# A change to a kernel

A Trainium2 kernel in raw Bass. Each change is traced through the code before it is run; then its result is given, and at the end why.

## The inputs

From the reference program:

~~~python
kernel_name = 'mk_vit_tower_d1_tok_img4096_r4_4be77d'
~~~

The reference program's inputs, by name, type and shape:

~~~text
x: float32 [64, 64, 64, 2]
L0_tok_A_abslog: float32 [64, 64]
L0_tok_A_phase: float32 [64, 64]
L0_attn_Wqkv: float32 [1024, 1088]
L0_attn_Wo: float32 [1024, 1024]
L0_ffn_A_w: float32 [512, 1024]
L0_ffn_B_w: float32 [1024, 512]
L0_ffn_Wq_w: float32 [16, 1024]
L0_ffn_keys: float32 [64, 16]
~~~

## The kernel

This version passes the check below. Parts that the changes do not touch are left out, as marked.

~~~python
import math
from contextlib import ExitStack
import numpy as np
import concourse.bass as bass
from concourse import mybir
F32 = mybir.dt.float32
F16 = mybir.dt.float16
I32 = mybir.dt.int32
# ... lines 9 to 15 stand in the diff
HEADS, DH = 32, 32
NE, RANK, TOPK, RDIM = 64, 8, 16, 16
BOT = NE * RANK
KT = HID // P
ZT = BOT // P
WO_PARTS = 4
TILES = BATCH * SEQ // P
# ... lines 23 to 25 left out
HALF = 512
NQ, NA, NB = 4, 16, 16
TK = NA + NB + NQ
HC = 4
CHUNKS = SEQ // HC
A_COLS, Q_COLS, B_COLS = slice(0, NA), slice(NA, NA + NQ), slice(NA + NQ, TK)
# ... lines 32 to 52 left out
BANK_OF = {user: bank for bank, users in BANKS.items() for user, _ in users}
# ... lines 54 to 60 left out
def wait(eng, sem, value):
    if isinstance(value, int) and value <= 0:
        return
    eng.wait_ge(sem, value)
# ... lines 65 to 72 left out
def vit_layer(nc, x, abslog, phase, wqkv, wo, aw, bw, wq, keys,
              ident_c, alibi_c, times_c, out):
    ctx = ExitStack()
    with ctx:
        def sb(name, shape, dt=F32):
            return ctx.enter_context(nc.sbuf_tensor(name, shape, dt))
        def sem(name):
            return ctx.enter_context(nc.semaphore(name))
        h_dram = nc.dram_tensor("h_rows", [BATCH * SEQ, HID], F32, kind="Internal").ap()
        QKV = HID + 2 * DH
        wqkv_s = sb("wqkv_s", [P, 2, KT, QKV], F16)
        wa_s = sb("wa_s", [P, 2, KT, BOT], F16)
        wr_s = sb("wr_s", [P, 2, KT, NE], F16)
        wb_s = sb("wb_s", [P, 2, ZT, HID], F16)
        wo_s = sb("wo_s", [P, 2, KT, HID], F16)
        stage = sb("stage", [P, KT * QKV])
        stage_a = wb_s[:, :, :, :].rearrange("p s k n -> p (s k n)").bitcast(F32)
        ident = sb("ident", [P, P])
        scales = sb("scales", [P, 5, 8])
# ... lines 92 to 94 left out
        RW, QW, AW, OW, BW = range(5)
# ... lines 96 to 98 left out
        def take(cols, dt=F32, rows=P):
            at = top[0]
            n = cols if dt == F32 else (cols + 1) // 2
            top[0] += n
            assert top[0] <= ARENA, top[0]
            v = arena[0:rows, at:at + n]
            return v if dt == F32 else v.bitcast(dt)
        al_s, ph_s = take(MODES, rows=SEQ), take(MODES, rows=SEQ)
        xin = [take(HC * 2 * MODES, rows=BATCH) for _ in range(2)]
        aT, phT = take(SEQ), take(SEQ)
        g4 = take(9 * SEQ).rearrange("p (k h) -> p k h", k=9)
        units = take(2 * SEQ).rearrange("p (m h) -> p m h", m=2)
        times = take(2 * TK).rearrange("p (v k) -> p v k", v=2)
        quarter = take(2)
        vtab = [take(SEQ * TK).rearrange("p (h k) -> p h k", k=TK) for _ in range(2)]
        gtab = [take(SEQ * NQ).rearrange("p (h q) -> p h q", q=NQ) for _ in range(2)]
        RW_ = NA * NB
        DW_ = NQ * BATCH
        at_parts = top[0]
# ... lines 118 to 123 stand in the diff
        top[0] = 0
        h_in = take(HID)
        h_res = take(HID)
        h_mid = [take(HID) for _ in range(2)]
        xn1, xn2 = h_in, take(HID)
        x_rows = take(2 * HID, F16)
        x1T = take(2 * HID, F16).rearrange("p (s k t) -> p s k t", s=2, k=KT)
        x2T = take(2 * HID, F16).rearrange("p (s k t) -> p s k t", s=2, k=KT)
        attT = take(2 * HID, F16).rearrange("p (s k t) -> p s k t", s=2, k=KT)
        qT = take(2 * HID, F16).rearrange("p (s g t) -> p s g t", s=2, g=KT)
        z_rows = take(2 * BOT, F16)
        zT = take(2 * BOT, F16).rearrange("p (s k t) -> p s k t", s=2, k=ZT)
        HP = HEADS * SEQ // 2
        p_rows = stage[:, 2 * HP * 2:2 * HP * 3].bitcast(F16).rearrange("t (p s w) -> t p s w", p=2, s=2)
        pT = stage[:, 2 * HP * 3:2 * HP * 4].bitcast(F16).rearrange("w (p s u t) -> w p s u t", p=2, s=2, t=P)
        k_rep = take(4 * DH)
        k_blk = take(2 * 2 * 4 * SEQ, F16).rearrange("p (s b j k) -> p s b j k", s=2, b=2, j=4)
        v_rows = take(2 * 2 * DH)
        v_blk = [take(2 * 2 * 2 * DH, F16).rearrange("p (s w) -> p s w", s=2) for _ in range(2)]
        probs = take(HEADS * SEQ)
        alibi = take(HEADS * SEQ)
        nmax, ssum, srec = take(HEADS), take(HEADS), take(HEADS)
        zg = take(BOT)
        bn = take(24).rearrange("p (l k) -> p l k", l=2)
        mv = take(4).rearrange("p (l k) -> p l k", l=2)
        rs = take(16).rearrange("p (l k) -> p l k", l=2)
        half_neg = take(1)
        r_sc, r_w1, r_w2, r_sel, r_exp, r_gate = (take(NE) for _ in range(6))
        m8a, m8b = take(8), take(8)
# ... lines 153 to 158 stand in the diff
        const_in = sem("const_in")
        tab_in = sem("tab_in")
        x_in = [sem(f"x_in{n}") for n in range(2)]
        k_stored = [sem(f"k_stored{n}") for n in range(2)]
        wqkv_in, wo_in, a_in, b_in = sem("wqkv_in"), sem("wo_in"), sem("a_in"), sem("b_in")
        poles_T = sem("poles_T")
        dve_steps = sem("dve_steps")
        poles_copied = sem("poles_copied")
        exponent_ready = sem("exponent_ready")
# ... lines 168 to 177 left out
        d_parts_ready = sem("d_parts_ready")
        r_ready = sem("r_ready")
        d_ready = sem("d_ready")
# ... lines 181 to 190 stand in the diff
        prep_hi = sem("prep_hi")
        prep_free = sem("prep_free")
# ... lines 193 to 227 left out
        def take_bank(eng, user, i):
            wait(eng, free[BANK_OF[user]], uses_before(user, i))
        def phase1_over(eng):
            eng.wait_ge(krow_ready, SEQ)
            for b in range(2):
                eng.wait_ge(k_stored[b], 64 * CHUNKS // 2)
        def apart(eng):
            eng.sem_inc(passed)
        block = ctx.enter_context(nc.Block())
        @block.sync
        def _(sp):
            for dst, src in ((ident[:, :], ident_c), (al_s, abslog), (ph_s, phase)):
                sp.dma_start(dst, src).then_inc(const_in, 16)
            sp.dma_start(times, times_c).then_inc(tab_in, 16)
            sp.dma_start(keys_s[0:NE, :], keys).then_inc(const_in, 16)
            sp.dma_start(wq_s, wq).then_inc(const_in, 16)
            x_v = x.rearrange("c h n t -> c (h n t)")
            def load_x(n, buf):
                w = HC * 2 * MODES
                sp.dma_start(xin[buf], x_v[:, bass.ds(n * w, w)]).then_inc(x_in[buf], 16)
            load_x(0, 0)
            load_x(1, 1)
            sp.dma_start(stage[:, :].rearrange("p (k n) -> p k n", k=KT),
                         wqkv.rearrange("(k p) n -> p k n", p=P)).then_inc(wqkv_in, 16)
            sp.dma_start(stage_a.rearrange("p (m k) -> p m k", m=ZT),
                         aw.rearrange("(m p) k -> p m k", p=P)).then_inc(a_in, 16)
# ... lines 254 to 267 stand in the diff
                store_k(n - 1, (n - 1) % 2)
            with sp.Fori(3, 3 + KT // 2) as j:
                for b in range(2):
# ... lines 271 to 274 left out
                    sp.dma_start(stage[:, bass.ds((n - 6) * HID, HID)],
                                 wo[bass.ds((n - 6) * P, P), :]).then_inc(wo_in, 16)
# ... lines 277 to 280 left out
            def load(dst, tile, done):
                sp.dma_start(dst, h_dram[bass.ds(tile * P, P), :]).then_inc(done, 16)
# ... lines 283 to 287 left out
            def step(i, odd, on):
# ... lines 289 to 330 left out
                if on("ffn"):
# ... lines 332 to 334 left out
                    apart(sp)
                    sp.dma_start(out[bass.ds((i - 2) * P, P), :], h_mid[odd]).then_inc(out_stored, 16)
# ... lines 337 to 339 left out
        def _(pe):
            eye = ident[:, :]
            pe.wait_ge(const_in, 16 * 5)
            for src, at in ((al_s, 0), (ph_s, 1)):
                for half in range(2):
                    mm = pe.matmul(ps[half * 64:half * 64 + 64, at, 0:SEQ], src, ident[0:SEQ, 0:SEQ],
                                   start=True, stop=True)
            mm.then_inc(poles_T, 1)
            pe.matmul(ps[0:RDIM, 2, 0:NE], keys_s[0:NE, :], ident[0:NE, 0:NE],
                      start=True, stop=True).then_inc(keys_T, 1)
            pe.wait_ge(keys_Ts, 1)
            for k in range(KT):
                mm = pe.matmul(ps[:, 3, k * NE:(k + 1) * NE], wq_s[:, k * P:(k + 1) * P], keysT_s[:, :],
# ... lines 353 to 358 stand in the diff
                apart(pe)
                v = xin[b].rearrange("c (h n t) -> c h t n", h=HC, t=2)
                for t in range(2):
                    for h in range(HC):
                        for half in range(2):
                            mm = pe.matmul(ps[half * 64:half * 64 + 64, b, (t * HC + h) * 64:(t * HC + h + 1) * 64],
                                           v[:, h, t, :], ident[0:BATCH, 0:BATCH], start=True, stop=True)
                mm.then_inc(xT_ready, 1)
# ... lines 367 to 381 stand in the diff
            chunk_turn(3, 1, 1)
            with pe.Fori(1, CHUNKS // 2 - 1) as j:
                for b in range(2):
                    chunk_contract(2 * j + b, b)
                    chunk_turn(2 * j + b + 2, j + 1, b)
# ... lines 387 to 392 stand in the diff
                if n in (0, KT):
                    pe.wait_ge(wscale, w + 1)
                if KT <= n < KT + 4:
                    take_bank(pe, f"s_{n % 4}", 1)
                wait(pe, prep_free, n - 3)
                for m in range(4):
                    mm = pe.transpose(bank[f"sc{n % 4}"][:, m * P:(m + 1) * P],
                                      src[:, 4 * part + m, g * P:(g + 1) * P], eye)
                mm.then_inc(prep_full, 1)
# ... lines 402 to 405 left out
            def product(dst, xt, w, ktiles, cols):
                return product_part(dst, xt, w, ktiles, cols, 0, ktiles)
            def product_part(dst, xt, w, ktiles, cols, k0, k1):
                for k in range(k0, k1):
                    for n, (s, ws) in enumerate(PASSES):
                        mm = pe.matmul(dst, xt[:, s, k, :], w[:, ws, k, cols],
                                       start=(k == 0 and n == 0), stop=(k == ktiles - 1 and n == 2))
                return mm
            def fill(user, i, mm):
                mm.then_inc(full[BANK_OF[user]], 1)
            def q_tiles(user, m0, m1):
                for m in range(m0, m1):
                    for k in range(KT):
                        for n, (s, ws) in enumerate(PASSES):
                            mm = pe.matmul(bank[BANK_OF[user]][:, (m % 4) * P:(m % 4 + 1) * P],
# ... lines 421 to 423 left out
            def scores(i, p):
# ... lines 425 to 430 left out
                for g in range(4):
                    for m, (s, ks) in enumerate(PASSES):
                        for r in range(2):
                            rows = slice(r * 64, (r + 1) * 64)
                            for b in range(2):
                                mm = pe.matmul(bank[f"sc{2 * p + r}"][b * 64:(b + 1) * 64, g * P:(g + 1) * P],
# ... lines 437 to 441 left out
            def attend(i, p, odd):
# ... lines 443 to 445 left out
                take_bank(pe, f"a_{p}", i)
                att = bank[BANK_OF[f"a_{p}"]].rearrange("p (c b t) -> p c b t", c=4, b=2)
                for b in range(2):
                    for m, (s, vs) in enumerate(PASSES):
                        for r in range(2):
                            mm = pe.matmul(att[r * 64:(r + 1) * 64, :, b, :],
# ... lines 452 to 454 left out
                fill(f"a_{p}", i, mm)
            def step(i, odd, on):
                if isinstance(i, int) and i == 0:
                    pe.wait_ge(wqkv_lo, KT)
                    pe.wait_ge(router_lo, 1)
                    pe.wait_ge(blocks_zero, 1)
                preparing = isinstance(i, int) and i == 1
                if on("attn"):
# ... lines 463 to 468 stand in the diff
                        if m == 3:
                            fill("q_0", i, mm)
                        if preparing:
                            prepare(KT + m)
                    wait(pe, keys_copied, i + 1)
                    take_bank(pe, "kT", i)
                    fill("kT", i, pe.transpose(bank["small"][:, 0:P], k_rep, eye))
                    take_bank(pe, "q_1", i)
                    q_tiles("q_1", 4, 6)
                    if preparing:
# ... lines 479 to 481 left out
                if preparing:
# ... lines 483 to 485 left out
                if on("ffn"):
                    wait(pe, x2_turned, 16 * (i - 1))
                    take_bank(pe, "r", i)
# ... lines 489 to 494 stand in the diff
                if on("proj"):
                    attend(i, 0, odd)
                    attend(i, 1, odd)
                if on("ffn"):
                    fill("z", i, product_part(bank["wide0"], x2T, wa_s, KT, slice(0, BOT), 2, KT))
                if on("proj"):
                    if isinstance(i, int) and i == 1:
                        pe.wait_ge(wo_lo, WO_PARTS)
                    emptied(pe, "a_1", i)
                    take_bank(pe, "o_0", i)
                    fill("o_0", i, product(bank["wide1"], attT, wo_s, KT, slice(0, HALF)))
                    take_bank(pe, "o_1", i)
                    fill("o_1", i, product(bank["wide2"], attT, wo_s, KT, slice(HALF, HID)))
                if on("ffn"):
                    wait(pe, z_turned, 16 * (i - 1))
                    take_bank(pe, "f_0", i)
                    fill("f_0", i, product(bank["wide0"], zT, wb_s, ZT, slice(0, HALF)))
                    take_bank(pe, "f_1", i)
                    fill("f_1", i, product(bank["sc3"], zT, wb_s, ZT, slice(HALF, HID)))
            steps(pe, step)
        @block.scalar
        def _(act):
# ... lines 517 to 522 stand in the diff
            act.wait_ge(quarter_set, 2)
            act.wait_ge(turn_ready, 1)
            for v, rows, cols, sign in ((0, im, A_COLS, -1), (0, im, Q_COLS, 1),
                                        (1, re, slice(0, NA + NQ), -1), (1, every, B_COLS, 1)):
                act.activation(vtab[v][rows, :, cols], turn[rows, :, cols], ACT.Sin,
                               scale=sign * TURN).then_inc(sin_done, 1)
            act.wait_ge(turn_ready, 2)
            for v, rows, cols, sign in ((0, re, slice(0, NA + NQ), 1), (0, every, B_COLS, 1),
                                        (1, im, A_COLS, -1), (1, im, Q_COLS, 1)):
                bias = quarter[rows, 0:1] if sign == 1 else quarter[rows, 1:2]
# ... lines 533 to 546 stand in the diff
                chunk(2 + b, 1, b)
                if b == 0:
                    act.wait_ge(wscale, QW + 1)
                for k in range(b * KT // 2, (b + 1) * KT // 2):
                    act.activation(wqkv_s[:, 0, k, :], stage[:, k * QKV:(k + 1) * QKV], cp,
                                   scale=scales[:, QW, 4:5]).then_inc(wqkv_hi, 1)
# ... lines 553 to 555 left out
            def prepare(n):
                w, g, part = PREPS[n]
                act.wait_ge(prep_full, n + 1)
                act.activation(ffn_weight(w)[1][:, 0, g, part * HALF:(part + 1) * HALF], bank[f"sc{n % 4}"], cp,
                               scale=scales[:, w, 4:5]).then_inc(prep_hi, 1)
            def split_wo(m):
                n = KT // WO_PARTS
                act.activation(wo_s[:, 0, m * n:(m + 1) * n, :],
                               stage[:, m * n * HID:(m + 1) * n * HID].rearrange("p (k n) -> p k n", n=HID), cp,
                               scale=scales[:, OW, 4:5]).then_inc(wo_hi, 1)
            act.wait_ge(wscale, AW + 1)
# ... lines 567 to 569 left out
            def hi(user, i, dst, done):
                filled(act, user, i)
                act.activation(dst, bank[BANK_OF[user]], cp).then_inc(done, 1)
            def halves(t, k0, nk):
                return t[:, 0, k0:k0 + nk, :].rearrange("p k t -> p (k t)")
            def step(i, odd, on):
                preparing = isinstance(i, int) and i == 1
                if on("ffn"):
                    wait(act, xn2_ready, i - 1)
                    wait(act, x1_turned, 16 * (min(i + 1, TILES) if isinstance(i, int) else i + 1))
                    act.activation(x_rows[:, 0:HID], xn2, cp).then_inc(x2_hi, 1)
                if on("attn"):
                    filled(act, "kv", i)
                    act.activation(k_rep.rearrange("p (j d) -> p j d", j=4),
                                   bank["small"][:, 0:DH].unsqueeze(1).broadcast_to([P, 4, DH]),
                                   cp).then_inc(keys_copied, 1)
# ... lines 586 to 595 left out
                    if isinstance(i, int) and i == 0:
                        act.wait_ge(wscale, OW + 1)
# ... lines 598 to 606 left out
                    act.activation(v_blk[odd][:, 0, :], v_rows, cp).then_inc(v_hi, 1)
# ... lines 608 to 616 left out
                if on("next"):
# ... lines 618 to 622 left out
                    act.activation(x_rows[:, 0:HID], xn1, cp).then_inc(x1_hi, 1)
# ... lines 624 to 637 left out
                if on("ffn"):
                    emptied(act, "z", i)
                    wait(act, z_turned, 16 * (i - 2))
                    act.activation(z_rows[:, 0:BOT], zg, cp).then_inc(z_hi, 1)
                if on("attn"):
                    exps(1)
                    if isinstance(i, int) and i == 0:
                        act.wait_ge(wo_lo, WO_PARTS)
                    for p in range(2):
                        wait(act, probs_ready, 2 * i + p + 1)
                        wait(act, probs_turned[p], 16 * i)
                        act.activation(p_rows[:, p, 0, :], probs[:, p * HP:(p + 1) * HP], cp).then_inc(probs_hi, 1)
            steps(act, step)
        @block.gpsimd
        def _(pool):
            def link(ins, n):
                ins.then_inc(pool_steps, 1)
# ... lines 655 to 668 stand in the diff
            pool.wait_ge(sin_done, 8)
            pool.tensor_tensor(re, vtab[0][:, :, one], etab[:, :, one], ALU.mult).then_inc(pole_read, 1)
# ... lines 671 to 677 stand in the diff
            link(pool.tensor_tensor(t4, re, phT, ALU.mult), 2)
            pool.tensor_tensor(gre, t0, t1, ALU.add)
            link(pool.tensor_tensor(gim, t3, t4, ALU.subtract), 3)
# ... lines 681 to 683 left out
            def chunk(n, b):
                wait(pool, r_parts_ready, n + 1)
                pool.tensor_tensor(r_full[b], r_full[b], r_term, ALU.add).then_inc(r_ready, 1)
                wait(pool, d_parts_ready, n + 1)
# ... lines 688 to 698 stand in the diff
            pool.memset(half_neg, -0.5).then_inc(blocks_zero, 1)
            pool.wait_ge(blocks_zero, 1)
            def rstd(l, n):
                done, v, base = rsd[l], rs[:, l, :], 6 * (n)
                wait(pool, mv_ready[l], n + 1)
                apart(pool)
# ... lines 705 to 712 left out
                apart(pool)
                pool.tensor_scalar(v[:, 4:5], v[:, 3:4], -0.5, 1.5, ALU.mult, ALU.add).then_inc(done, 1)
                pool.wait_ge(done, base + 5)
                pool.tensor_tensor(v[:, 5:6], v[:, 1:2], v[:, 4:5], ALU.mult).then_inc(done, 1)
# ... lines 717 to 728 stand in the diff
            cnt = [0]
            def link(ins):
                cnt[0] += 1
                ins.then_inc(dve_steps, 1)
                dve.wait_ge(dve_steps, cnt[0])
            def wrap(dst, src, n_):
                link(dve.tensor_scalar(n_, src, 1 / (2 * math.pi), ROUND, ALU.mult, ALU.add))
                link(dve.tensor_scalar(n_, n_, ROUND, None, ALU.subtract))
                link(dve.scalar_tensor_tensor(dst, n_, -TWO_PI_HI, src, ALU.mult, ALU.add))
                link(dve.scalar_tensor_tensor(dst, n_, -TWO_PI_LO, dst, ALU.mult, ALU.add))
            dve.wait_ge(poles_T, 1)
# ... lines 740 to 745 stand in the diff
            link(dve.tensor_scalar(p_hi, p_hi, ROUND_13, None, ALU.subtract))
            for m, power in ((0, NB), (1, NA * NB)):
                link(dve.tensor_scalar(units[:, m, :], p_hi, float(power), None, ALU.mult))
            link(dve.scalar_tensor_tensor(p_lo, p_hi, -TWO_PI_HI, phT, ALU.mult, ALU.add))
            link(dve.scalar_tensor_tensor(p_lo, p_hi, -TWO_PI_LO, p_lo, ALU.mult, ALU.add))
            link(dve.tensor_scalar(p_lo, p_lo, 1 / (2 * math.pi), None, ALU.mult))
            link(dve.tensor_tensor(p_sum, p_hi, p_lo, ALU.add))
            whole = g4[:, 4:6, :]
            link(dve.tensor_scalar(whole, units, ROUND, ROUND, ALU.add, ALU.subtract))
# ... lines 755 to 761 stand in the diff
                                        times[:, 1, cols].unsqueeze(1).broadcast_to([P, SEQ, w]), ALU.mult)
                link(ins)
            link(dve.tensor_scalar(turn_abs, turn, ROUND, ROUND, ALU.add, ALU.subtract))
            dve.tensor_tensor(turn, turn, turn_abs, ALU.subtract).then_inc(turn_ready, 1)
            dve.wait_ge(turn_ready, 1)
            dve.tensor_scalar(turn_abs.bitcast(I32), turn.bitcast(I32), 0x7FFFFFFF, None,
# ... lines 768 to 775 stand in the diff
                link(dve.reciprocal(scales[:, w, 3:4], scales[:, w, 2:3]))
# ... lines 777 to 796 stand in the diff
            tmp = [turn[:, :, v * NQ:(v + 1) * NQ] for v in range(2)]
            dve.tensor_tensor(gtab[0], s1, grb, ALU.mult)
            dve.tensor_tensor(tmp[0], s2, gib, ALU.mult)
            dve.tensor_tensor(gtab[1], s2, grb, ALU.mult)
            link(dve.tensor_tensor(tmp[1], s1, gib, ALU.mult))
# ... lines 802 to 817 stand in the diff
                                             xs.unsqueeze(2).broadcast_to([P, HC, NQ, BATCH]),
                                             gtab[v][:, hs, :].unsqueeze(3).broadcast_to([P, HC, NQ, BATCH]), ALU.mult)
                wait(dve, r_ready, n)
                r_product(r_term, 1)
                wait(dve, k_ready, HC * (n - 1))
                r_product(r_full[b], 0).then_inc(r_parts_ready, 1)
                wait(dve, xT_ready, n + 1)
                d_product(d_full[b], 0)
                wait(dve, d_ready, n)
# ... lines 827 to 837 stand in the diff
                    chunk(2 * j + b, b)
                    wait(dve, wqkv_hi, 2 * j + b - 3)
                    k = bass.ds(2 * j + b - 4, 1)
                    dve.scalar_tensor_tensor(
                        wqkv_s[:, 1, k, :], stage[:, :].rearrange("p (k n) -> p k n", k=KT)[:, k, :],
                        scales[:, QW, 4:5], wqkv_s[:, 0, k, :], ALU.mult, ALU.subtract).then_inc(wqkv_lo, 1)
# ... lines 844 to 846 left out
            dve.wait_ge(a_in, 16)
            weight_max(AW, stage_a)
# ... lines 849 to 855 stand in the diff
                w, g, part = PREPS[n]
                cols, dst = slice(part * HALF, (part + 1) * HALF), ffn_weight(w)[1]
                dve.wait_ge(prep_hi, n + 1)
                dve.scalar_tensor_tensor(dst[:, 1, g, cols], bank[f"sc{n % 4}"], scales[:, w, 4:5],
                                         dst[:, 0, g, cols], ALU.mult, ALU.subtract).then_inc(prep_free, 1)
            for n in range(KT):
                prepare(n)
            link(dve.scalar_tensor_tensor(c_score, inv[QW], SOFT_SCALE, inv[QW], ALU.mult, ALU.mult))
            phase1_over(dve)
            def lo(user, i, t, k0, nk, done, count):
                wait(dve, done, count)
                dve.tensor_tensor(t[:, 1, k0:k0 + nk, :].rearrange("p k t -> p (k t)"), bank[BANK_OF[user]],
                                  t[:, 0, k0:k0 + nk, :].rearrange("p k t -> p (k t)"),
                                  ALU.subtract).then_inc(free[BANK_OF[user]], 1)
            def norm_stats(l, src, n):
                for k in range(2):
                    dve.bn_stats(bn[:, l, 6 * k:6 * k + 6], src[:, k * HALF:(k + 1) * HALF]).then_inc(stats1, 1)
# ... lines 873 to 875 left out
            def normalise(l, src, dst, n, done):
                wait(dve, rsd[l], 6 * (n + 1))
                dve.tensor_scalar(dst, src, mv[:, l, 0:1], rs[:, l, 5:6], ALU.subtract, ALU.mult).then_inc(done, 1)
            def split_wo(m):
# ... lines 880 to 882 left out
                dve.scalar_tensor_tensor(wo_s[:, 1, m * n:(m + 1) * n, :].rearrange("p k n -> p (k n)"),
                                         stage[:, cols], scales[:, OW, 4:5],
                                         wo_s[:, 0, m * n:(m + 1) * n, :].rearrange("p k n -> p (k n)"),
                                         ALU.mult, ALU.subtract).then_inc(wo_lo, 1)
            def step(i, odd, on):
                if on("ffn"):
                    wait(dve, x2_hi, i - 1)
                    dve.tensor_tensor(x_rows[:, HID:2 * HID], xn2, x_rows[:, 0:HID], ALU.subtract).then_inc(x2_lo, 1)
# ... lines 891 to 893 left out
                if on("attn"):
                    lo("q_0", i, qT, 0, 4, q_hi, 2 * i + 1)
                    wait(dve, keys_hi, i + 1)
                    for j in range(4):
                        rows = slice(j * 32, j * 32 + 32)
                        ins = dve.tensor_tensor(k_blk[rows, 1, :, j, :],
# ... lines 900 to 903 left out
                    dve.tensor_tensor(v_blk[odd][:, 1, :], v_rows, v_blk[odd][:, 0, :], ALU.subtract).then_inc(v_lo, 1)
# ... lines 905 to 917 left out
                if on("ffn"):
# ... lines 919 to 921 left out
                    dve.tensor_scalar(r_sc, bank["small"][:, 0:NE], inv[RW], None, ALU.mult).then_inc(free["small"], 1)
# ... lines 923 to 936 left out
                    dve.tensor_scalar(r_exp, r_sc, m8a[:, 0:1], None, ALU.subtract).then_inc(route, 1)
# ... lines 938 to 948 left out
                def row_max(n):
                    emptied(dve, f"s_{2 * n + 1}", i)
                    hh = slice(n * 16, (n + 1) * 16)
                    dve.tensor_reduce(nmax[:, hh], p3[:, hh, :], AX, ALU.max, negate=True).then_inc(max_ready, 1)
# ... lines 953 to 973 left out
                if on("next"):
                    wait(dve, x1_hi, i + 2)
                    dve.tensor_tensor(x_rows[:, HID:2 * HID], xn1, x_rows[:, 0:HID], ALU.subtract).then_inc(x1_lo, 1)
                if on("ffn"):
                    wait(dve, z_hi, i - 1)
                    dve.tensor_tensor(z_rows[:, BOT:2 * BOT], zg, z_rows[:, 0:BOT], ALU.subtract).then_inc(z_lo, 1)
# ... lines 980 to 987 left out
                def low_probs(n):
                    wait(dve, probs_hi, 2 * i + n + 1)
                    dve.tensor_tensor(p_rows[:, n, 1, :], probs[:, n * HP:(n + 1) * HP], p_rows[:, n, 0, :],
                                      ALU.subtract).then_inc(probs_lo, 1)
# ... lines 992 to 1014 left out
                if on("proj"):
                    middle(1)
                    wait(dve, stats2, 2 * i)
                    apart(dve)
# ... lines 1019 to 1023 left out
                if on("ffn"):
                    result(0)
                    result(1)
# ... lines 1027 to 1040 stand in the diff
    base = 2.0 ** (-2.0 ** (-(math.log2(n) - 3)))
    return (base ** np.arange(1, n + 1, dtype=np.float64)).astype(np.float32)
def _constants():
    ident = np.eye(P, dtype=np.float32)
    pos = np.arange(SEQ)
    bias = _slopes(HEADS)[None, :, None] * (pos[None, None, :] - pos[:, None, None]).astype(np.float32)
    bias = np.where(pos[None, None, :] <= pos[:, None, None], bias, np.float32(-1e30)).astype(np.float32)
    alibi = np.concatenate([bias, bias]).reshape(P, HEADS * SEQ)
    powers = np.zeros((2, TK), np.float32)
    for cols, unit in ((A_COLS, NB), (Q_COLS, NA * NB), (B_COLS, 1)):
        powers[1, cols] = np.arange(cols.stop - cols.start)
        powers[0, cols] = unit * powers[1, cols]
    times = np.ascontiguousarray(np.broadcast_to(powers.reshape(-1), (P, 2 * TK)))
    return {"ident": ident, "alibi": alibi, "times": times}
# ... lines 1055 to 1069 left out
~~~

## The check

Each version is built for the chip and then run in the instruction-level simulator with its race detector on. The run must end, and the outputs must be finite and agree with the reference within bounds. A version can fail by a data race, a semaphore race, a deadlock, NaN or inf, wrong values, a read of memory that it has not written, or a refusal by the build. The simulator fills memory that was never written with NaN and refuses most reads of bytes that still belong to an earlier tile.

## Change 1, to the kernel above

~~~diff
--- before.py
+++ after.py
@@ -9,7 +9,6 @@
 ALU = mybir.AluOpType
 ACT = mybir.ActivationFunctionType
 AX = mybir.AxisListType.X
-RMAX = bass.bass_isa.ReduceOp.max
 P = 128
 BATCH, SEQ, HID = 64, 64, 1024
 MODES = 64
@@ -118,6 +117,7 @@
         r_full, d_full = ([take(HC * RW_) for _ in range(2)] for _ in range(2))
         r_term, d_term = take(HC * RW_), take(HC * DW_)
         krow = [take(HC * HALF) for _ in range(2)]
+        router = take(KT * NE)
         wq_s = krow[1][0:RDIM, 0:HID]
         top[0] = at_parts
         turn, turn_abs, etab = (take(SEQ * TK).rearrange("p (h k) -> p h k", k=TK) for _ in range(3))
@@ -153,6 +153,8 @@
         r_one = take(4)
         ps = ctx.enter_context(nc.psum_tensor("ps", [P, 8, HALF], F32))
         bank = {name: ps[:, n, :] for n, name in enumerate(BANKS)}
+        k_bank = [ps[:, 2 + e, :] for e in range(2)]
+        alpha = [ps[:, 4 + 2 * v:6 + 2 * v, :].rearrange("p b (h k) -> p (b h) k", k=NA) for v in range(2)]
         full = {b: sem(f"{b}_full") for b in BANKS}
         free = {b: sem(f"{b}_free") for b in BANKS}
         passed = sem("passed")
@@ -181,10 +183,11 @@
         k_ready = sem("k_ready")
         krow_ready = sem("krow_ready")
         wmax = sem("wmax")
-        wmax_all = sem("wmax_all")
+        wmax_spread = sem("wmax_spread")
         wscale = sem("wscale")
         wqkv_hi, wqkv_lo = sem("wqkv_hi"), sem("wqkv_lo")
         wo_hi, wo_lo = sem("wo_hi"), sem("wo_lo")
+        router_out = sem("router_out")
         router_filled, router_hi, router_lo = sem("router_filled"), sem("router_hi"), sem("router_lo")
         pool_steps = sem("pool_steps")
         prep_full = sem("prep_full")
@@ -254,14 +257,14 @@
             def next_x(n, b):
                 wait(sp, xT_ready, n + 1)
                 load_x(n + 2, b)
-            k_v = h_dram.rearrange("(c h) (qh ql r) -> ql c h qh r", h=SEQ, ql=2, r=RW_)
+            k_v = h_dram.rearrange("(c h) t -> h c t", h=SEQ)
             def store_k(n, b):
-                wait(sp, krow_ready, HC * (n + 1))
-                src = krow[b].rearrange("p (h q r) -> p h q r", h=HC, q=2)
-                for ql in range(2):
-                    for qh in range(2):
-                        sp.dma_start(k_v[ql, :, bass.ds(n * HC, HC), qh, :],
-                                     src[ql * BATCH:(ql + 1) * BATCH, :, qh, :]).then_inc(k_stored[b], 16)
+                for s in range(2):
+                    wait(sp, krow_ready, HC * n + 2 * s + 2)
+                    for j in range(2):
+                        apart(sp)
+                        sp.dma_start(k_v[bass.ds(n * HC + 2 * s + j, 1)].rearrange("h c t -> (h c) t"),
+                                     krow[b][j * BATCH:(j + 1) * BATCH, s * HID:(s + 1) * HID]).then_inc(k_stored[b], 16)
             next_x(0, 0)
             for n in range(1, 6):
                 next_x(n, n % 2)
@@ -353,6 +356,9 @@
                                start=True, stop=True)
             mm.then_inc(router_filled, 1)
             pe.wait_ge(poles_copied, 2)
+            def spread_max(w, to):
+                pe.wait_ge(wmax, w + 1)
+                pe.matmul(to, scales[:, w, 0:1].broadcast_to([P, P]), eye, start=True, stop=True).then_inc(wmax_spread, 1)
             def chunk_turn(n, j, b):
                 pe.wait_ge(x_in[b], 16 * (j + 1))
                 wait(pe, d_parts_ready, n - 1)
@@ -367,15 +373,22 @@
             def chunk_contract(n, b):
                 wait(pe, r_ready, n + 1)
                 wait(pe, d_ready, n + 1)
-                for h in range(HC):
-                    wait(pe, krow_ready, HC * (n - 1) + h + 1)
-                    for q in range(2):
-                        mm = pe.matmul(ps[:, 4 + h, q * RW_:(q + 1) * RW_],
-                                       d_full[b][:, h * DW_ + q * P:h * DW_ + (q + 1) * P],
-                                       r_full[b][:, h * RW_:(h + 1) * RW_], start=True, stop=True)
-                    mm.then_inc(k_ready, 1)
+                for s in range(2):
+                    for e in range(2):
+                        wait(pe, krow_ready, HC * n + 2 * s + e - 1)
+                        for q in (2 * e, 2 * e + 1):
+                            for j in range(2):
+                                h = 2 * s + j
+                                mm = pe.matmul(k_bank[e][j * 64:(j + 1) * 64, (q % 2) * RW_:(q % 2 + 1) * RW_],
+                                               d_full[b][:, h * DW_ + q * BATCH:h * DW_ + (q + 1) * BATCH],
+                                               r_full[b][:, h * RW_:(h + 1) * RW_], start=True, stop=True)
+                        mm.then_inc(k_ready, 1)
             for b in range(2):
                 chunk_turn(b, 0, b)
+            spread_max(RW, ps[:, 2, 0:P])
+            pe.wait_ge(router_out, 1)
+            spread_max(QW, ps[:, 3, 0:P])
+            pe.wait_ge(wscale, QW + 1)
             chunk_contract(0, 0)
             chunk_turn(2, 1, 0)
             chunk_contract(1, 1)
@@ -387,6 +400,7 @@
             for b in range(2):
                 chunk_contract(CHUNKS - 2 + b, b)
             pe.wait_ge(krow_ready, SEQ)
+            spread_max(AW, bank["sc3"][:, 0:P])
             def prepare(n):
                 w, g, part = PREPS[n]
                 src, _ = ffn_weight(w)
@@ -463,6 +477,11 @@
                     wait(pe, x1_turned, 16 * (i + 1))
                     take_bank(pe, "kv", i)
                     fill("kv", i, product(bank["small"][:, 0:2 * DH], x1T, wqkv_s, KT, slice(HID, QKV)))
+                    if isinstance(i, int) and i == 0:
+                        spread_max(OW, bank["sc3"][:, 0:P])
+                    if preparing:
+                        take_bank(pe, "s_3", i)
+                        spread_max(BW, bank["sc3"][:, 0:P])
                     take_bank(pe, "q_0", i)
                     for m in range(4):
                         mm = q_tiles("q_0", m, m + 1)
@@ -489,6 +508,8 @@
                     fill("r", i, product(bank["small"][:, 0:NE], x2T, wr_s, KT, slice(0, NE)))
                     take_bank(pe, "z", i)
                     product_part(bank["wide0"], x2T, wa_s, KT, slice(0, BOT), 0, 2)
+                if isinstance(i, int) and i == 0:
+                    pe.wait_ge(wscale, OW + 1)
                 if on("attn"):
                     scores(i, 0)
                     scores(i, 1)
@@ -517,6 +538,8 @@
             cp = ACT.Copy
             act.wait_ge(keys_T, 1)
             act.activation(keysT_s[:, :], ps[0:RDIM, 2, 0:NE], cp).then_inc(keys_Ts, 1)
+            act.wait_ge(router_filled, 1)
+            act.activation(router, ps[:, 3, :], cp).then_inc(router_out, 1)
             act.wait_ge(exponent_ready, 1)
             act.activation(etab, etab, ACT.Exp).then_inc(exp_done, 1)
             re, im, every = slice(0, MODES), slice(MODES, P), slice(0, P)
@@ -533,14 +556,14 @@
                 act.activation(vtab[v][rows, :, cols], turn_abs[rows, :, cols], ACT.Sin, bias=bias,
                                scale=-sign * TURN).then_inc(sin_done, 1)
             act.wait_ge(wscale, RW + 1)
-            act.activation(wr_s[:, 0, :, :].rearrange("p k e -> p (k e)"), ps[:, 3, :], cp,
+            act.activation(wr_s[:, 0, :, :].rearrange("p k e -> p (k e)"), router, cp,
                            scale=scales[:, RW, 4:5]).then_inc(router_hi, 1)
             def chunk(n, j, b):
                 if not isinstance(j, int) or j > 0:
                     act.wait_ge(k_stored[b], 64 * j)
-                for h in range(HC):
-                    wait(act, k_ready, HC * n + h + 1)
-                    act.activation(krow[b][:, h * HALF:(h + 1) * HALF], ps[:, 4 + h, :], cp).then_inc(krow_ready, 1)
+                for u in range(HC):
+                    wait(act, k_ready, HC * n + u + 1)
+                    act.activation(krow[b][:, u * HALF:(u + 1) * HALF], k_bank[u % 2], cp).then_inc(krow_ready, 1)
             for b in range(2):
                 chunk(b, 0, b)
             for b in range(2):
@@ -655,14 +678,6 @@
                 pool.wait_ge(pool_steps, n)
             pool.memset(quarter[:, 0:1], math.pi / 2).then_inc(quarter_set, 1)
             pool.memset(quarter[:, 1:2], -math.pi / 2).then_inc(quarter_set, 1)
-            pool.wait_ge(poles_copied, 2)
-            pool.wait_ge(tab_in, 16)
-            pool.tensor_tensor(etab, aT.unsqueeze(2).broadcast_to([P, SEQ, TK]),
-                               times[:, 0, :].unsqueeze(1).broadcast_to([P, SEQ, TK]),
-                               ALU.mult).then_inc(exponent_ready, 1)
-            def scale_of_all(w):
-                pool.wait_ge(wmax, w + 1)
-                pool.partition_all_reduce(scales[:, w, 1:2], scales[:, w, 0:1], P, RMAX).then_inc(wmax_all, 1)
             re, im, t2, t0, t1, t3, t4, gre, gim = (g4[:, k, :] for k in range(9))
             one = NA + NQ + 1
             pool.wait_ge(exp_done, 1)
@@ -671,7 +686,6 @@
             pool.tensor_tensor(im, vtab[1][:, :, one], etab[:, :, one], ALU.mult).then_inc(pole_read, 1)
             pool.wait_ge(pole_read, 2)
             link(pool.tensor_scalar(re, re, -1.0, None, ALU.add), 1)
-            scale_of_all(RW)
             pool.tensor_tensor(t0, re, aT, ALU.mult)
             pool.tensor_tensor(t1, im, phT, ALU.mult)
             pool.tensor_tensor(t3, im, aT, ALU.mult)
@@ -688,11 +702,9 @@
                 pool.tensor_tensor(d_full[b], d_full[b], d_term, ALU.add).then_inc(d_ready, 1)
             for b in range(2):
                 chunk(b, b)
-            scale_of_all(QW)
             with pool.Fori(1, CHUNKS // 2) as j:
                 for b in range(2):
                     chunk(2 * j + b, b)
-            scale_of_all(AW)
             phase1_over(pool)
             link(pool.memset(k_blk, 0.0), 4)
             link(pool.memset(v_rows, 0.0), 5)
@@ -717,12 +729,8 @@
             def step(i, odd, on):
                 if on("next"):
                     rstd(0, i + 1)
-                if isinstance(i, int) and i == -1:
-                    scale_of_all(OW)
                 if on("proj"):
                     rstd(1, i - 1)
-                if isinstance(i, int) and i == 0:
-                    scale_of_all(BW)
             steps(pool, step)
         @block.vector
         def _(dve):
@@ -740,6 +748,10 @@
             dve.tensor_copy(aT, ps[:, 0, 0:SEQ]).then_inc(poles_copied, 1)
             dve.tensor_copy(phT, ps[:, 1, 0:SEQ]).then_inc(poles_copied, 1)
             dve.wait_ge(poles_copied, 2)
+            dve.wait_ge(tab_in, 16)
+            dve.tensor_tensor(etab, aT.unsqueeze(2).broadcast_to([P, SEQ, TK]),
+                              times[:, 0, :].unsqueeze(1).broadcast_to([P, SEQ, TK]),
+                              ALU.mult).then_inc(exponent_ready, 1)
             wrap(phT, phT, g4[:, 3, :])
             p_hi, p_lo, p_sum, p_tmp = (g4[:, k, :] for k in range(4))
             link(dve.tensor_scalar(p_hi, phT, 1 / (2 * math.pi), ROUND_13, ALU.mult, ALU.add))
@@ -755,7 +767,6 @@
             link(dve.tensor_tensor(units, units, whole, ALU.subtract))
             for m, power in ((0, NB), (1, NA * NB)):
                 link(dve.scalar_tensor_tensor(units[:, m, :], p_lo, float(power), units[:, m, :], ALU.mult, ALU.add))
-            dve.wait_ge(tab_in, 16)
             for unit, cols in ((units[:, 0, :], A_COLS), (units[:, 1, :], Q_COLS), (p_sum, B_COLS)):
                 w = cols.stop - cols.start
                 ins = dve.tensor_tensor(turn[:, :, cols], unit.unsqueeze(2).broadcast_to([P, SEQ, w]),
@@ -768,8 +779,9 @@
                               ALU.bitwise_and).then_inc(turn_ready, 1)
             def weight_max(w, view):
                 dve.tensor_reduce(scales[:, w, 0:1], view, AX, ALU.max, apply_absolute_value=True).then_inc(wmax, 1)
-            def weight_scale(w):
-                dve.wait_ge(wmax_all, w + 1)
+            def weight_scale(w, spread):
+                dve.wait_ge(wmax_spread, w + 1)
+                link(dve.tensor_reduce(scales[:, w, 1:2], spread, AX, ALU.max))
                 link(dve.tensor_scalar(scales[:, w, 1:2], scales[:, w, 1:2], 1e-30, None, ALU.max))
                 link(dve.tensor_scalar(scales[:, w, 2:3].bitcast(I32), scales[:, w, 1:2].bitcast(I32),
                                        0x7F800000, None, ALU.bitwise_and))
@@ -777,20 +789,22 @@
                 link(dve.tensor_scalar(scales[:, w, 5:6], scales[:, w, 2:3], 0.125, None, ALU.mult))
                 dve.tensor_scalar(scales[:, w, 4:5], scales[:, w, 3:4], 8.0, None, ALU.mult).then_inc(wscale, 1)
                 dve.wait_ge(wscale, w + 1)
-            dve.wait_ge(wqkv_in, 16)
-            wqkv_cut = KT // 2 * QKV
-            dve.tensor_reduce(scales[:, QW, 1:2], stage[:, 0:wqkv_cut], AX, ALU.max, apply_absolute_value=True)
-            dve.wait_ge(router_filled, 1)
-            weight_max(RW, ps[:, 3, :])
+            dve.wait_ge(router_out, 1)
+            weight_max(RW, router)
             den, t0 = g4[:, 2, :], units[:, 0, :]
             link(dve.scalar_tensor_tensor(den, aT, 0.5, aT, ALU.mult, ALU.mult))
             link(dve.scalar_tensor_tensor(t0, phT, 0.5, phT, ALU.mult, ALU.mult))
             link(dve.tensor_tensor(t0, den, t0, ALU.add))
             dve.reciprocal(den, t0).then_inc(poles_inverse, 1)
+            dve.wait_ge(wqkv_in, 16)
+            weight_max(QW, stage[:, :])
             dve.wait_ge(pole_read, 2)
-            link(dve.tensor_tensor(vtab[0], vtab[0], etab, ALU.mult))
-            weight_scale(RW)
-            link(dve.tensor_tensor(vtab[1], vtab[1], etab, ALU.mult))
+            rest = slice(NA, TK)
+            for v in range(2):
+                dve.tensor_tensor(alpha[v], vtab[v][:, :, A_COLS], etab[:, :, A_COLS], ALU.mult)
+                link(dve.tensor_tensor(vtab[v][:, :, rest], vtab[v][:, :, rest], etab[:, :, rest], ALU.mult))
+            weight_scale(RW, ps[:, 2, 0:P])
+            weight_scale(QW, ps[:, 3, 0:P])
             dve.wait_ge(g_ready, 2)
             s1, s2 = (vtab[v][:, :, Q_COLS] for v in range(2))
             grb, gib = (g4[:, k, :].unsqueeze(2).broadcast_to([P, SEQ, NQ]) for k in (7, 8))
@@ -802,16 +816,12 @@
             dve.tensor_tensor(gtab[0], gtab[0], tmp[0], ALU.add).then_inc(tabs_ready, 1)
             dve.tensor_tensor(gtab[1], gtab[1], tmp[1], ALU.subtract).then_inc(tabs_ready, 1)
             dve.wait_ge(tabs_ready, 2)
-            dve.wait_ge(router_hi, 1)
-            dve.scalar_tensor_tensor(wr_s[:, 1, :, :].rearrange("p k e -> p (k e)"), ps[:, 3, :], scales[:, RW, 4:5],
-                                     wr_s[:, 0, :, :].rearrange("p k e -> p (k e)"),
-                                     ALU.mult, ALU.subtract).then_inc(router_lo, 1)
             def chunk(n, b):
                 hs = bass.ds(n * HC, HC)
                 def r_product(dst, v):
-                    alpha = vtab[v][:, hs, A_COLS].unsqueeze(3).broadcast_to([P, HC, NA, NB])
-                    beta = vtab[v][:, hs, B_COLS].unsqueeze(2).broadcast_to([P, HC, NA, NB])
-                    return dve.tensor_tensor(dst.rearrange("p (h a b) -> p h a b", h=HC, a=NA), alpha, beta, ALU.mult)
+                    a = alpha[v][:, hs, :].unsqueeze(3).broadcast_to([P, HC, NA, NB])
+                    b = vtab[v][:, hs, B_COLS].unsqueeze(2).broadcast_to([P, HC, NA, NB])
+                    return dve.tensor_tensor(dst.rearrange("p (h a b) -> p h a b", h=HC, a=NA), a, b, ALU.mult)
                 def d_product(dst, v):
                     xs = ps[:, b, v * HC * 64:(v + 1) * HC * 64].rearrange("p (h c) -> p h c", h=HC)
                     return dve.tensor_tensor(dst.rearrange("p (h q c) -> p h q c", h=HC, q=NQ),
@@ -827,11 +837,11 @@
                 d_product(d_term, 1).then_inc(d_parts_ready, 1)
             for b in range(2):
                 chunk(b, b)
-            link(dve.tensor_reduce(scales[:, QW, 2:3], stage[:, wqkv_cut:KT * QKV], AX, ALU.max,
-                                   apply_absolute_value=True))
-            dve.tensor_tensor(scales[:, QW, 0:1], scales[:, QW, 1:2], scales[:, QW, 2:3], ALU.max).then_inc(wmax, 1)
+            dve.wait_ge(router_hi, 1)
+            dve.scalar_tensor_tensor(wr_s[:, 1, :, :].rearrange("p k e -> p (k e)"), router, scales[:, RW, 4:5],
+                                     wr_s[:, 0, :, :].rearrange("p k e -> p (k e)"),
+                                     ALU.mult, ALU.subtract).then_inc(router_lo, 1)
             chunk(2, 0)
-            weight_scale(QW)
             chunk(3, 1)
             with dve.Fori(2, 2 + KT // 2) as j:
                 for b in range(2):
@@ -849,7 +859,7 @@
             dve.wait_ge(wo_in, 16 * KT)
             wo_cut = KT // 4 * HID
             dve.tensor_reduce(scales[:, OW, 1:2], stage[:, 0:wo_cut], AX, ALU.max, apply_absolute_value=True)
-            weight_scale(AW)
+            weight_scale(AW, bank["sc3"][:, 0:P])
             inv = [scales[:, w, 5:6] for w in range(5)]
             c_score, c_proj, c_ffn = (consts[:, k:k + 1] for k in range(3))
             def prepare(n):
@@ -1027,14 +1037,14 @@
                 if isinstance(i, int) and i == 0:
                     dve.wait_ge(b_in, 16)
                     weight_max(BW, stage[:, 0:ZT * HID])
-                    weight_scale(BW)
+                    weight_scale(BW, bank["sc3"][:, 0:P])
                     link(dve.scalar_tensor_tensor(c_ffn, inv[AW], FFN_SCALE, inv[BW], ALU.mult, ALU.mult))
                 if isinstance(i, int) and i == -1:
                     link(dve.tensor_reduce(scales[:, OW, 2:3], stage[:, wo_cut:KT * HID], AX, ALU.max,
                                            apply_absolute_value=True))
                     dve.tensor_tensor(scales[:, OW, 0:1], scales[:, OW, 1:2], scales[:, OW, 2:3],
                                       ALU.max).then_inc(wmax, 1)
-                    weight_scale(OW)
+                    weight_scale(OW, bank["sc3"][:, 0:P])
                     link(dve.tensor_tensor(c_proj, inv[QW], inv[OW], ALU.mult))
             steps(dve, step)
 def _slopes(n):
~~~

### Trace

**Step 1. Hunks in order.**
- `RMAX` removed.
- `router = take(KT * NE)` added after `krow`.
- `k_bank` names PSUM banks 2 and 3; `alpha` names banks 4 to 7.
- `wmax_all` becomes `wmax_spread`; `router_out` is new.
- SP `store_k` stores per (s, j), still incrementing `k_stored`.
- PE gains `spread_max`, a new `chunk_contract`, waits on `router_out` and `wscale`, and spreads for all five weights.
- ACT copies bank 3 to `router` and drains `k_bank[u % 2]`.
- Pool loses `etab` and `scale_of_all`.
- DVE makes `etab`, writes `alpha`, and reduces the spread row; `router_lo` moves.

**Step 2. Space.** `at_parts`: 128+1024+128+576+128+72+2+4608+512 = 7178 columns. Then 2048 (`r_full`), 2048 (`d_full`), 2048 (terms), 4096 (`krow`), 512 (`router`) give 17930, 71720 bytes. The phase 2 layout comes to about 17441 columns, so phase 1 is now the larger. `ARENA` is defined in unprinted lines. The other printed tensors take 34816+16384+2048+16384+32768+34816+512+160 = 137888 bytes; with the arena's minimum, 209608 of about 212800, leaving about 3200 for the small unprinted tensors. It can fit, but the assert depends on the unseen constant. This stays an open risk.

**Step 3. Who overlaps `router`?** Relative to `at_parts` it lies at 10240..10752. `turn`, `turn_abs`, `etab` end at 6912; `wq_s` is in `krow[1]` at 8192..10240. No phase 1 overlap. Phase 2 tensors there are the last small ones (the end of `r_gate`, `m8a`, `m8b`, `r_one`), reached after `phase1_over`. DVE's last `router` read precedes chunk 2 on its own queue, and ACT's `router_hi` read was waited for by DVE. Disjoint in time.

**Step 4. `etab` on DVE.** DVE waits `poles_copied` 2 and `tab_in` 16, then multiplies and increments `exponent_ready`. `wrap(phT...)` does not touch `aT`. Pool lost its own `poles_copied` wait; does it read `phT` too early? It waits `exp_done`, then `sin_done` 8, which follows `turn_ready` 2, after every DVE write of `phT`. Ordered. DVE's read of `etab` follows `pole_read` 2, which follows ACT's `exp_done`.

**Step 5. Spread arithmetic.** lhsT is `scales[:, w, 0:1]` broadcast to [128,128], rhs the identity: out[i,j] = sum_p m[p]·I[p,j] = m[j]. Every partition holds all 128 maxima, and `tensor_reduce` along X gives the common maximum. Both operands are fp32 in SBUF, with the output in one bank. Partitions 0..127 of `scales[:, w, 0:1]` are written by `weight_max` before `wmax` reaches w+1. Legal and complete.

**Step 6. RW and QW.** Bank 2 held the keys transpose, read by ACT before `keys_Ts`, for which PE waited. The RW spread waits `wmax` 1. Bank 3 held the router product; PE waits `router_out` 1 before the QW spread, after ACT's copy. DVE reads bank 2 then 3; PE waits `wscale` 2 before `chunk_contract(0)` writes either. A cycle? DVE needs `wqkv_in` (issued by SP before any dependent wait) and `pole_read`; PE needs only `x_in`, `wmax`, `router_out`. ACT's router copy needs `router_filled`, which PE issued earlier. No cycle.

**Step 7. `alpha`.** `4 + 2 * v:6 + 2 * v` is [P,2,512], viewed as 64 rows of 16: h 0..31 in the first bank, 32..63 in the second. A chunk of four h never straddles. Writes are fp32. `r_product` has one PSUM input, and `beta`, now `b`, is in SBUF, within the one-PSUM-tensor rule of the Trainium skill's "PSUM — Partial Sum Buffer". The local `b` inside `r_product` does not reach `r_full[b]`, evaluated in `chunk`. Each `alpha` write precedes a linked op on the same engine; `weight_scale` and `tabs_ready` waits follow before chunk 0. In phase 1 nothing printed on PE or ACT touches banks 4..7.

Is `vtab` altered too soon? Pool reads column 21 before `pole_read` 2, and DVE waits on it. A_COLS of `vtab` stays raw, and the later code reads only Q and B columns from it.

**Step 8. Contract counts.** Unit U = 4n+2s+e waits `krow_ready` ≥ U-1, so unit U-2, same bank, has been copied. n=0: -1, 0, 1, 2. n=7: 27, 28, 29, 30. n=15, last: U=63 waits 62. ACT unit u waits `k_ready` 4n+u+1 and reads `k_bank[u % 2]`, with u=2s+e: same bank. PE writes the other bank meanwhile, so no bank collision. Four `k_ready` per chunk keeps DVE's `HC * (n - 1)` meaning chunk n-2.

Within a unit, j=0 and j=1 use partitions 0-63 and 64-127; q pairs use disjoint 256-column halves. Each `start=True` clears bits only, not data, per the same page, and nothing accumulates. The values stand.

**Step 9. Store.** `krow[b]` partition j·64+c, column s·1024+e·512+(q%2)·256+r, is t = q·256+r of h=4n+2s+j. The destination is row c·64+h, columns 0..1023: the same placement as the old (qh ql r). The wait `HC * n + 2 * s + 2` covers units 2s and 2s+1. Four DMAs per chunk give 64 on `k_stored[b]`, matching ACT's `64 * j` and `phase1_over` (512). The rearrangement `"h c t -> (h c) t"` merges a size-1 h, so one stride suffices in fact; the builder's treatment is not printed.

**Step 10. AW.** PE waits `krow_ready` 64, so all k_bank reads are done, and DVE's phase 1 products precede the last contracts. Whatever bank `sc3` is, it is idle. `prepare(0)` waits `wscale` for AW before any transpose, so `prepare(3)` cannot overwrite the row. DVE gets there through `wo_in`, which needs no later PE work in the printed lines.

**Step 11. OW.** DVE at i=-1 waits for PE's spread inside i=0, after `kv`. Does `kv` need DVE beyond that wait? It needs `x1_turned` 16; tile 0's `x1_lo` is issued in the `next` block of step -1, before `weight_scale(OW, ...)`. `router_lo`, `wqkv_lo` and `blocks_zero` come earlier. No cycle. `sc3` last held `prepare(7)`; its DVE read precedes the `wmax` 4 increment on the same queue, and ACT's read precedes `prep_hi` 8. The scores wait for `wscale` OW+1. q_0, q_1 and kT run between; kT is printed in `small`, while the q banks are in the left-out table.

**Step 12. BW.** At i=1 PE takes `s_3`, so DVE has emptied tile 0's scores, then waits `wmax` 5. DVE issued tile 1's `x1_lo` before stopping at step 0's end, so `kv` of tile 1 can proceed. `prepare(KT)` waits `wscale` BW+1, protecting `sc3` from `prepare(11)`. `uses_before` is undisturbed because spreads increment no `full` or `free`.

**Step 13. Remaining waits.** `router_lo` waits `router_hi`, which ACT issues before its chunks after `wscale` 1; no loop. Half maxima of OW sit in slot 1:2 and are consumed into 0:1 before the spread reduction overwrites 1:2. Pool's `link` numbers did not involve the removed calls.

**Step 14. Weighing.** No printed ordering, count or operand fails. The riskiest new access is `sc3` as a borrowed bank beside the scores, closed by `pe.wait_ge(wscale, OW + 1)` and `take_bank(pe, "s_3", i)`. What remains is the unseen `ARENA`, the q banks, and the size-1 merge. A pass is the forecast.

Verdict before the run: it passes the check (chance of passing: 83 in 100).

### Result

The version passed the check. It also gave the right result on a Trainium2 chip.

## Why change 1 passed

A near version failed with a data race:

~~~text
PsumBankConflict: PSUM bank conflict (core 0): DVE READ(ps) and the earlier PE WRITE(ps) both use PSUM bank 2, partitions 0-31, and nothing orders them: the earlier instruction is PE instruction #47 and engine DVE is only synchronized with PE instructions through #46.
Prior Instruction I-744 :  PE Matmult wait:S[wmax]>=2 out=[dt.float32@ps_set+1152:[[4096, 128], [1, 128]]] in=[dt.float32@ident_set:[[128, 128], [1, 128]], dt.float32@scales_set+8:[[40, 128], [0, 128]]] start_tensor_calc=True stop_tensor_calc=True tile_size=(128, 128) tile_position=(0, 0)  update:S[wmax_spread]++1
[cut]
~~~

From that version to this one:

~~~diff
--- before.py
+++ after.py
@@ -387,7 +387,7 @@
                 chunk_turn(b, 0, b)
             spread_max(RW, ps[:, 2, 0:P])
-            spread_max(QW, ps[:, 2, P:2 * P])
+            pe.wait_ge(router_out, 1)
+            spread_max(QW, ps[:, 3, 0:P])
             pe.wait_ge(wscale, QW + 1)
-            pe.wait_ge(router_out, 1)
             chunk_contract(0, 0)
             chunk_turn(2, 1, 0)
@@ -805,5 +805,5 @@
                 link(dve.tensor_tensor(vtab[v][:, :, rest], vtab[v][:, :, rest], etab[:, :, rest], ALU.mult))
             weight_scale(RW, ps[:, 2, 0:P])
-            weight_scale(QW, ps[:, 2, P:2 * P])
+            weight_scale(QW, ps[:, 3, 0:P])
             dve.wait_ge(g_ready, 2)
             s1, s2 = (vtab[v][:, :, Q_COLS] for v in range(2))
~~~

The tightest place is the overlap of two maximum spreads. DVE increments `wmax` to 2 through `weight_max(QW, stage[:, :])` before it runs `weight_scale(RW, ps[:, 2, 0:P])`. The QW spread on PE can therefore write while DVE still reduces the RW row. `spread_max(QW, ps[:, 3, 0:P])` puts that write in bank 3, while DVE reads bank 2.

The near version wrote `ps[:, 2, P:2 * P]`. Its message shows this: the PE matmul waiting for `wmax` >= 2 writes at offset 1152 = 2 × 512 + 128, and DVE, synchronized only through PE #46, reads bank 2. Disjoint columns do not help. The rule comes from the message and from the skill page on PSUM: two engines must be ordered per bank and quadrant.

Bank 3 was holding the router product, so `pe.wait_ge(router_out, 1)` now stands before the spread. ACT's copy of bank 3 into `router` is then complete, and DVE takes the RW maximum from SBUF. `pe.wait_ge(wscale, QW + 1)` keeps `chunk_contract(0, 0)` out of banks 2 and 3 until DVE has read both rows. This version passed the simulator, and separately gave the right result on the chip.

The trace in hindsight. Step 6 decided it. It did not say that the QW write can run during DVE's RW read, which is why separate banks matter; step 14 ranked `sc3` as riskier instead. Step 6 is false in "PE needs only `x_in`, `wmax`, `router_out`": `const_in`, `keys_Ts` and `poles_copied` stand before these, and they close no cycle. Step 5 is false for OW: its `scales[:, OW, 0:1]` is written by the `dve.tensor_tensor(..., ALU.max)` that increments `wmax`, not by `weight_max`. Step 13 is loose on the same weight: only the first part's maximum sits in slot 1:2, and the other part's is in 2:3. Neither changes the order or the outcome. The recounted space (17930 columns, 209608 bytes) and the contract waits (up to 62) hold. Steps 2, 10, 11 and 12 rested partly on the left-out `ARENA`, bank table, `PREPS` and `uses_before`. The result settles the doubts about the arena's size, the q banks and the size-1 merge.

To carry over. When a cross-partition maximum is moved to a PE matmul into PSUM, check whether the next spread can be written while the previous row is still read. If it can, the two need different banks or a wait that holds the next spread until the previous row has been read, and a new bank's earlier reader needs a wait before the write.
